# A change to a kernel

A Trainium2 kernel in raw Bass. Each change is traced through the code before it is run; then its result is given, and at the end why.

## The inputs

From the reference program:

~~~python
kernel_name = 'mk_conv_preact_d1_conv_nchw384_946706'
_drawn_inputs = setup_inputs
def setup_inputs(seed: int = 0):
    np.random.seed(seed)
    _w = jnp.asarray
    def _rec_inputs():
        import jax
        import jax.numpy as jnp
        _gk = jax.random.key(seed)
        x = -4.65e-05 + 0.9999 * jax.random.normal(jax.random.fold_in(_gk, 1), (32, 384, 64, 64), jnp.float32)
        return x
    x = _rec_inputs()
    def _L0_conv_setup():
        import jax, jax.numpy as jnp
        from jax import lax
        import numpy as np
        H, W = (64, 64)
        K = 5
        SIGMA = 0.5
        CHAN_PER_POS = 8
        INIT_STRIDE = 16
        BATCH = 32
        def _num_offsets(h, w, s):
            ny = (h - s) // s * 2 + 1
            nx = (w - s) // s * 2 + 1
            return (ny, nx, ny * nx - 1)
        def _displace(x, off_int):
            _, _, _, h, w = x.shape
            def shift_one(xp, dxy):
                dx, dy = (dxy[0], dxy[1])
                ys = jnp.arange(h) - dy
                xs = jnp.arange(w) - dx
                ym = (ys >= 0) & (ys < h)
                xm = (xs >= 0) & (xs < w)
                ysc = jnp.clip(ys, 0, h - 1)
                xsc = jnp.clip(xs, 0, w - 1)
                out = xp[:, :, ysc][:, :, :, xsc]
                return out * (ym[:, None] & xm[None, :]).astype(xp.dtype)
            return jax.vmap(shift_one, in_axes=(1, 0), out_axes=1)(x, off_int)
        key = jax.random.key(seed)
        k1, k2 = jax.random.split(key)
        ny, nx, npos = _num_offsets(H, W, INIT_STRIDE)
        C = npos * CHAN_PER_POS
        x = jax.random.normal(k1, (BATCH, C, H, W), dtype=jnp.float32)
        offs = []
        for ih in range(-(ny // 2), ny // 2 + 1):
            for iw in range(-(nx // 2), nx // 2 + 1):
                if ih == 0 and iw == 0:
                    continue
                offs.append([iw * INIT_STRIDE, ih * INIT_STRIDE])
        offset = jnp.asarray(np.array(offs, dtype=np.float32))
        offset = offset + jax.random.uniform(k2, offset.shape, dtype=jnp.float32, minval=-0.4, maxval=0.4)
        return {'x': x, 'offset': offset}
    _L0_conv_all = _L0_conv_setup()
    _L0_conv_in = {k: v for k, v in _L0_conv_all.items() if k in ('offset', )}
    del _L0_conv_all
    return {
        "x": x,
        "L0_conv_offset": _L0_conv_in["offset"],
    }
def setup_inputs(seed=0):
    import zlib
    import numpy as np
    out = dict(_drawn_inputs(seed))
    spreads = {}
    factors = {}
    for name, (base, spread) in spreads.items():
        noise = np.random.default_rng([zlib.crc32(name.encode()), seed]).standard_normal(out[name].shape)
        drawn = base * np.exp(spread * noise) if base else spread * noise
        out[name] = jnp.asarray(drawn.astype(out[name].dtype))
    for name, factor in factors.items():
        out[name] = (out[name] * factor).astype(out[name].dtype)
    return out
~~~

## The kernel

This version passes the check below.

~~~python
import concourse.bass as bass
from concourse import mybir
from contextlib import ExitStack
F32 = mybir.dt.float32
F16 = mybir.dt.float16
I32 = mybir.dt.int32
ALU = mybir.AluOpType
ACT = mybir.ActivationFunctionType
AX = mybir.AxisListType
BATCH, CH, HW = 32, 384, 64
P = 128
POSITIONS = 48
B = 2
LANES = 4
R = 4
BLOCKS = HW // R
SUPER = 24
NSUPER = CH // SUPER
Q = SUPER // LANES
POS = 3
QP = Q // POS
GROUPS = 2
QG = Q // GROUPS
ROW = R * HW
STEP = Q * ROW
HALF = QG * ROW
CHUNK = HALF // 2
STEPS = BATCH // B
TOTAL = NSUPER * STEPS
SLOTS = 16
QUAD = 4
AHEAD = 10
DRAIN = 3
KINDS = R + 1
TAPS = 5
EPS = 1e-5
ROUND = 12582912.0
FAR = 200.0
def displaced_conv(nc: bass.Bass, x: bass.AP, offset: bass.AP, out: bass.AP):
    def tiled(a):
        return a.rearrange("(m b) (s q a) (h r) w -> m b s (a h) q (r w)", b=B, s=NSUPER, q=Q, a=LANES, r=R)
    x_t, out_t = tiled(x), tiled(out)
    off_row = offset.rearrange("(o p) k -> o (p k)", o=1)
    with ExitStack() as ctx:
        def sb(name, shape, dt=F32):
            return ctx.enter_context(nc.sbuf_tensor(name, shape, dt))
        def sem(name):
            return ctx.enter_context(nc.semaphore(name))
        xin = sb("xin", [P, SLOTS, Q, ROW])
        norm = sb("norm", [P, 2, R, Q * HW])
        norm_hi = sb("norm_hi", [P, 2, R, Q * HW], F16)
        norm_lo = sb("norm_lo", [P, 2, R, Q * HW], F16)
        y = sb("y", [P, 2, POS, R, LANES, 32])
        stats = sb("stats", [P, 4, 2, 2 * GROUPS, 6])
        both = sb("both", [P, 2, QUAD * GROUPS, 3])
        mean_sq = sb("mean_sq", [P, 2, QUAD * GROUPS])
        minus_mean = sb("minus_mean", [P, 2, QUAD * GROUPS])
        inner = sb("inner", [P, 2, QUAD * GROUPS])
        spread = sb("spread", [P, 2, QUAD * GROUPS])
        var = sb("var", [P, 2, QUAD * GROUPS])
        rstd = sb("rstd", [P, 2, QUAD * GROUPS])
        bias = sb("bias", [P, 2, QUAD * GROUPS])
        mhalf = sb("mhalf", [P, QUAD * GROUPS])
        ones = sb("ones", [P, P])
        next_hi = sb("next_hi", [P, POS, R, P], F16)
        next_lo = sb("next_lo", [P, POS, R, P], F16)
        ay_hi = sb("ay_hi", [P, POS, R, P], F16)
        ay_lo = sb("ay_lo", [P, POS, R, P], F16)
        ax = sb("ax", [P, POS, HW])
        lane_i = sb("lane_i", [P, 1], I32)
        lane = sb("lane", [P, 1])
        half_lane = sb("half_lane", [P, 1])
        low_a = sb("low_a", [P, 1])
        low = sb("low", [P, 1])
        image = sb("image", [P, 1])
        same = sb("same", [P, B])
        back = sb("back", [P, 1])
        column_i = sb("column_i", [P, P // B, B], I32)
        column = sb("column", [P, P // B, B])
        grid_i = sb("grid_i", [P, KINDS, HW], I32)
        grid = sb("grid", [P, KINDS, HW])
        src_i = sb("src_i", [P, KINDS], I32)
        src = sb("src", [P, KINDS])
        off = sb("off", [P, POSITIONS, 2])
        offc = sb("offc", [P, POSITIONS, 2])
        rnd_a = sb("rnd_a", [P, POSITIONS, 2])
        rnd = sb("rnd", [P, POSITIONS, 2])
        sub = sb("sub", [P, POSITIONS, 2])
        tap = sb("tap", [P, TAPS, POSITIONS * 2])
        tap_sq = sb("tap_sq", [P, TAPS, POSITIONS * 2])
        tap_e = sb("tap_e", [P, TAPS, POSITIONS * 2])
        tap_sum = sb("tap_sum", [P, POSITIONS, 2])
        tap_inv = sb("tap_inv", [P, POSITIONS, 2])
        shift5 = sb("shift5", [P, POSITIONS, KINDS])
        sub5 = sb("sub5", [P, POSITIONS, KINDS])
        inv5 = sb("inv5", [P, POSITIONS, KINDS])
        place5 = sb("place5", [P, POSITIONS, KINDS])
        ok_lo = sb("ok_lo", [P, POSITIONS, KINDS])
        ok_hi = sb("ok_hi", [P, POSITIONS, KINDS])
        valid5 = sb("valid5", [P, POSITIONS, KINDS])
        gain5 = sb("gain5", [P, POSITIONS, KINDS])
        t_int = sb("t_int", [P, POS, KINDS, HW])
        t_full = sb("t_full", [P, POS, KINDS, HW])
        t_isq = sb("t_isq", [P, POS, KINDS, HW])
        t_fsq = sb("t_fsq", [P, POS, KINDS, HW])
        t_exp = sb("t_exp", [P, POS, KINDS, HW])
        t_msk = sb("t_msk", [P, POS, KINDS, HW])
        t_val = sb("t_val", [P, POS, KINDS, HW])
        t_hi = sb("t_hi", [P, POS, R, HW], F16)
        t_lo = sb("t_lo", [P, POS, R, HW], F16)
        yp = ctx.enter_context(nc.psum_tensor("yp", [P, LANES, 512], F32))
        xp = ctx.enter_context(nc.psum_tensor("xp", [P, 4, 2, R * HW], F32))
        loaded = [sem(f"loaded{i}") for i in range(SLOTS)]
        stored = [sem(f"stored{i}") for i in range(SLOTS)]
        off_loaded = sem("off_loaded")
        bn_done = sem("bn_done")
        stats_ready = sem("stats_ready")
        stat_summed = sem("stat_summed")
        sums_ready = sem("sums_ready")
        small = sem("small")
        coef_ready = sem("coef_ready")
        norm_ready = sem("norm_ready")
        hi0_ready = sem("hi0_ready")
        hi1_ready = sem("hi1_ready")
        lo_ready = sem("lo_ready")
        y_done = sem("y_done")
        y_ready = sem("y_ready")
        x_done = sem("x_done")
        result_ready = sem("result_ready")
        consts = sem("consts")
        filled = sem("filled")
        shifts = sem("shifts")
        prep = sem("prep")
        taps_sq = sem("taps_sq")
        taps_exp = sem("taps_exp")
        dist_ready = sem("dist_ready")
        sq_ready = sem("sq_ready")
        exp_ready = sem("exp_ready")
        made = sem("made")
        t_hi_ready = sem("t_hi_ready")
        t_lo_ready = sem("t_lo_ready")
        next_hi_ready = sem("next_hi_ready")
        next_lo_ready = sem("next_lo_ready")
        mats_ready = sem("mats_ready")
        ax_ready = sem("ax_ready")
        block = ctx.enter_context(nc.Block())
        SMALLS = 6
        MADES = 2
        MATS = 2
        IOTAS = 2 * LANES + 1 + LANES + 2 * 2
        FILLS = 2
        ADDS = 2
        def run(step):
            def superblock(c, head=False, tail=False):
                for s in range(STEPS):
                    step(c, s, head, tail)
            superblock(0, head=True)
            with nc_engine[0].Fori(1, NSUPER - 1) as c:
                superblock(c)
            superblock(NSUPER - 1, tail=True)
        nc_engine = [None]
        @block.sync
        def _(sync):
            sync.dma_start(off[:, :, :], off_row.to_broadcast([P, 2 * POSITIONS])).then_inc(off_loaded, 16)
            def load(c, s):
                for b in range(B):
                    sync.dma_start(xin[b:P:B, s], x_t[s, b, c]).then_inc(loaded[s], 16)
            def store(c, s):
                for b in range(B):
                    sync.dma_start(out_t[s, b, c], xin[b:P:B, s]).then_inc(stored[s], 16)
            def body(c, head=False, tail=False):
                for s in range(STEPS):
                    sync.wait_ge(result_ready, ADDS * (STEPS * c + s + 2))
                    store(c, s)
                    back_s = (s - DRAIN) % SLOTS
                    if s >= DRAIN and not tail:
                        sync.wait_ge(stored[back_s], 16 * B * (c + 1))
                        load(c + 1, back_s)
                    if s < DRAIN and not head:
                        sync.wait_ge(stored[back_s], 16 * B * c)
                        load(c, back_s)
            for s in range(SLOTS):
                load(0, s)
            body(0, head=True)
            with sync.Fori(1, NSUPER - 1) as c:
                body(c)
            body(NSUPER - 1, tail=True)
            for s in range(SLOTS):
                sync.wait_ge(stored[s], 16 * B * NSUPER)
        @block.gpsimd
        def _(pool):
            nc_engine[0] = pool
            for a in range(LANES):
                rows = slice(32 * a, 32 * a + 32)
                pool.iota(grid_i[rows, 0:R, :], pattern=[[1, R], [-1, R], [-R, BLOCKS]], base=0,
                          channel_multiplier=R // B).then_inc(consts, 1)
                pool.iota(src_i[rows, 0:R], pattern=[[1, R]], base=0, channel_multiplier=R // B).then_inc(consts, 1)
                pool.iota(lane_i[rows], pattern=[[0, 1]], base=0, channel_multiplier=1).then_inc(consts, 1)
            pool.wait_ge(consts, 3 * LANES)
            pool.iota(column_i[:], pattern=[[0, P // B], [1, B]], base=0, channel_multiplier=0).then_inc(consts, 1)
            pool.wait_ge(consts, 3 * LANES + 1)
            for q in range(QP):
                rows = slice(64 * q, 64 * q + 64)
                pool.iota(grid_i[rows, R:KINDS, :], pattern=[[0, 1], [-1, HW]], base=0,
                          channel_multiplier=1).then_inc(consts, 1)
                pool.iota(src_i[rows, R:KINDS], pattern=[[0, 1]], base=0, channel_multiplier=1).then_inc(consts, 1)
            pool.wait_ge(consts, IOTAS)
            pool.memset(mhalf[:, :], -0.5).then_inc(filled, 1)
            def distances(c):
                if c is 0:
                    pool.wait_ge(shifts, 1)
                else:
                    pool.wait_ge(mats_ready, MATS * c)
                at = bass.ds(POS * c, POS)
                pool.tensor_tensor(t_int[:], grid[:, None, :, :].to_broadcast([P, POS, KINDS, HW]),
                                   shift5[:, at, :].unsqueeze(3).to_broadcast([P, POS, KINDS, HW]),
                                   ALU.add).then_inc(dist_ready, 1)
                pool.wait_ge(dist_ready, 2 * c + 1)
                pool.tensor_tensor(t_full[:], t_int[:],
                                   sub5[:, at, :].unsqueeze(3).to_broadcast([P, POS, KINDS, HW]),
                                   ALU.add).then_inc(dist_ready, 1)
            def low_matrices(c):
                pool.wait_ge(t_hi_ready, c + 1)
                pool.tensor_tensor(t_lo[:], t_val[:, :, 0:R], t_hi[:], ALU.subtract).then_inc(t_lo_ready, 1)
            def square_means(pair, j):
                pool.wait_ge(bn_done, 2 * GROUPS * 2 * (pair + 1))
                means = stats[:, j].rearrange("p t g s -> p (t g) s")
                pool.tensor_tensor(means[:, :, 0:6:3], means[:, :, 1:6:3], means[:, :, 1:6:3],
                                   ALU.mult).then_inc(stats_ready, 1)
            def coefficients(quad, v):
                mean = both[:, v, :, 1]
                pool.wait_ge(sums_ready, 2 * (quad + 1))
                pool.tensor_tensor(mean_sq[:, v], mean, mean, ALU.mult).then_inc(small, 1)
                pool.tensor_scalar(minus_mean[:, v], mean, -1.0, 0.0, ALU.mult, ALU.add).then_inc(small, 1)
                pool.tensor_scalar(inner[:, v], both[:, v, :, 2], 2.0 / CHUNK, EPS, ALU.mult,
                                   ALU.add).then_inc(small, 1)
                pool.wait_ge(small, SMALLS * quad + 3)
                pool.tensor_tensor(spread[:, v], inner[:, v], both[:, v, :, 0], ALU.add).then_inc(small, 1)
                pool.wait_ge(small, SMALLS * quad + 4)
                pool.tensor_tensor(var[:, v], spread[:, v], mean_sq[:, v], ALU.subtract).then_inc(small, 1)
                pool.wait_ge(small, SMALLS * quad + 5)
                pool.tensor_tensor(rstd[:, v], var[:, v], mhalf[:, :], ALU.pow).then_inc(small, 1)
                pool.wait_ge(small, SMALLS * quad + 6)
                pool.tensor_tensor(bias[:, v], minus_mean[:, v], rstd[:, v], ALU.mult).then_inc(coef_ready, 1)
            def low_part(t, v, g, first=False):
                if g == 0:
                    pool.wait_ge(hi0_ready, t + 1)
                    if not first:
                        pool.wait_ge(y_done, t - 1)
                else:
                    pool.wait_ge(hi1_ready, t + 1)
                    pool.wait_ge(norm_ready, GROUPS * (t + 1))
                cols = slice(QG * HW * g, QG * HW * (g + 1))
                pool.tensor_tensor(norm_lo[:, v, :, cols], norm[:, v, :, cols], norm_hi[:, v, :, cols],
                                   ALU.subtract).then_inc(lo_ready, 1)
            distances(0)
            square_means(0, 0)
            square_means(1, 1)
            coefficients(0, 0)
            low_matrices(0)
            square_means(2, 2)
            square_means(3, 3)
            for g in range(GROUPS):
                low_part(0, 0, g, first=True)
            def step(c, s, head, tail):
                t, quad = STEPS * c + s, QUAD * c + s // QUAD
                more = not (tail and s == STEPS - 1)
                for g in range(GROUPS):
                    if more:
                        low_part(t + 1, (s + 1) % 2, g, first=head and s == 0)
                if s % QUAD == 1 and not (tail and s // QUAD + 1 >= STEPS // QUAD):
                    coefficients(quad + 1, (s // QUAD + 1) % 2)
                if s % 2 == 0 and not (tail and s // 2 + 4 >= STEPS // 2):
                    square_means(STEPS // 2 * c + s // 2 + 4, s // 2 % 4)
                if not tail:
                    if s == 3:
                        distances(c + 1)
                    if s == 8:
                        low_matrices(c + 1)
            run(step)
        @block.vector
        def _(dve):
            nc_engine[0] = dve
            n = [0]
            def own(ins):
                n[0] += 1
                ins.then_inc(prep, 1)
            def settle():
                dve.wait_ge(prep, n[0])
            def tsc(o, i, s1, s2, op0, op1):
                own(nc.vector.tensor_scalar(o, i, s1, s2, op0, op1))
            def shift_and_fraction():
                dve.wait_ge(consts, IOTAS)
                own(nc.vector.tensor_copy(lane[:], lane_i[:]))
                own(nc.vector.tensor_copy(column[:], column_i[:]))
                own(nc.vector.tensor_copy(grid[:], grid_i[:]))
                own(nc.vector.tensor_copy(src[:], src_i[:]))
                settle()
                tsc(half_lane[:], lane[:], 0.5, -0.25, ALU.mult, ALU.add)
                settle()
                tsc(low_a[:], half_lane[:], ROUND, 0.0, ALU.add, ALU.add)
                settle()
                tsc(low[:], low_a[:], -ROUND, 0.0, ALU.add, ALU.add)
                settle()
                own(nc.vector.scalar_tensor_tensor(out=image[:], in0=low[:], scalar=-2.0, in1=lane[:],
                                                   op0=ALU.mult, op1=ALU.add))
                settle()
                own(nc.vector.tensor_copy(same[:, 1:2], image[:]))
                tsc(same[:, 0:1], image[:], -1.0, 1.0, ALU.mult, ALU.add)
                tsc(back[:], image[:], -float(R // B), 0.0, ALU.mult, ALU.add)
                settle()
                nc.vector.tensor_scalar(ones[:].rearrange("p (n b) -> p n b", b=B), column[:], image[:, 0:1],
                                        1.0 / 256, ALU.is_equal, ALU.mult).then_inc(filled, 1)
                tsc(grid[:, 0:R], grid[:, 0:R], back[:, 0:1], 0.0, ALU.add, ALU.add)
                tsc(src[:, 0:R], src[:, 0:R], back[:, 0:1], 0.0, ALU.add, ALU.add)
                dve.wait_ge(off_loaded, 16)
                tsc(offc[:], off[:], FAR, -FAR, ALU.min, ALU.max)
                settle()
                tsc(rnd_a[:], offc[:], ROUND, 0.0, ALU.add, ALU.add)
                settle()
                tsc(rnd[:], rnd_a[:], -ROUND, 0.0, ALU.add, ALU.add)
                settle()
                own(nc.vector.tensor_tensor(sub[:], offc[:], rnd[:], ALU.subtract))
                for kind in range(KINDS):
                    own(nc.vector.tensor_copy(shift5[:, :, kind], rnd[:, :, 1 if kind < R else 0]))
                settle()
                for kind in range(KINDS):
                    own(nc.vector.tensor_copy(sub5[:, :, kind], sub[:, :, 1 if kind < R else 0]))
                for k in range(TAPS):
                    tsc(tap[:, k, :], sub[:].rearrange("p n k -> p (n k)"), float(k - TAPS // 2), 0.0, ALU.add, ALU.add)
                settle()
                nc.vector.engine_nop().then_inc(shifts, 1)
                nc.vector.engine_nop().then_inc(taps_sq, 1)
            def all_gains():
                own(nc.vector.tensor_tensor(place5[:], shift5[:],
                                            src[:, None, :].to_broadcast([P, POSITIONS, KINDS]), ALU.add))
                settle()
                tsc(ok_lo[:], place5[:], 0.0, 0.0, ALU.is_ge, ALU.add)
                tsc(ok_hi[:], place5[:], float(HW - 1), 0.0, ALU.is_le, ALU.add)
                dve.wait_ge(taps_exp, 1)
                own(nc.vector.tensor_reduce(tap_sum[:].rearrange("p n k -> p (n k)"),
                                            tap_e[:].rearrange("p t m -> p m t"), AX.X, ALU.add))
                settle()
                own(nc.vector.reciprocal(tap_inv[:], tap_sum[:]))
                own(nc.vector.tensor_tensor(valid5[:], ok_lo[:], ok_hi[:], ALU.mult))
                settle()
                for kind in range(KINDS):
                    own(nc.vector.tensor_copy(inv5[:, :, kind], tap_inv[:, :, 1 if kind < R else 0]))
                settle()
                own(nc.vector.tensor_tensor(gain5[:], valid5[:], inv5[:], ALU.mult))
                settle()
            def values(c):
                dve.wait_ge(exp_ready, c + 1)
                if c is not 0:
                    dve.wait_ge(ax_ready, c)
                nc.vector.scalar_tensor_tensor(out=t_msk[:].rearrange("p a k w -> p (a k w)"),
                                               in0=t_isq[:].rearrange("p a k w -> p (a k w)"), scalar=4.0,
                                               in1=t_exp[:].rearrange("p a k w -> p (a k w)"),
                                               op0=ALU.is_le, op1=ALU.mult).then_inc(made, 1)
                dve.wait_ge(made, MADES * c + 1)
                nc.vector.tensor_tensor(t_val[:], t_msk[:],
                                        gain5[:, bass.ds(POS * c, POS), :].unsqueeze(3).to_broadcast([P, POS, KINDS, HW]),
                                        ALU.mult).then_inc(made, 1)
            def fill_low(c):
                dve.wait_ge(t_lo_ready, c + 1)
                if c is not 0:
                    dve.wait_ge(mats_ready, MATS * c)
                for b in range(B):
                    nc.vector.tensor_scalar(next_lo[:].rearrange("p n r (m b) -> p (n r m) b", b=B)[:, :, b],
                                            t_lo[:].rearrange("p n r m -> p (n r m)"), same[:, b:b + 1], 0.0,
                                            ALU.mult, ALU.add).then_inc(next_lo_ready, 1)
            def swap_rows(c):
                if c is not 0:
                    dve.wait_ge(y_done, STEPS * c)
                dve.wait_ge(next_lo_ready, B * (c + 1))
                nc.vector.tensor_copy(ay_lo[:], next_lo[:]).then_inc(mats_ready, 1)
                dve.wait_ge(next_hi_ready, B * (c + 1))
                nc.vector.tensor_copy(ay_hi[:], next_hi[:]).then_inc(mats_ready, 1)
            def swap_columns(c):
                dve.wait_ge(made, MADES * (c + 1))
                if c is not 0:
                    dve.wait_ge(x_done, ADDS * STEPS * c)
                nc.vector.tensor_copy(ax[:], t_val[:, :, R, :]).then_inc(ax_ready, 1)
            def statistics(c, s, t, g, pair=None):
                if g == 0:
                    dve.wait_ge(loaded[s], 16 * B * (c + 1))
                if pair is not None:
                    dve.wait_ge(stat_summed, pair - 3)
                for h in range(2):
                    nc.vector.bn_stats(stats[:, s // 2 % 4, s % 2, 2 * g + h, :],
                                       xin[:, s, QG * g:QG * (g + 1)].rearrange("p q f -> p (q f)")
                                       [:, CHUNK * h:CHUNK * (h + 1)]).then_inc(bn_done, 1)
            def sums(pair, j):
                n = 2 * GROUPS
                dve.wait_ge(stat_summed, pair + 1)
                nc.vector.tensor_reduce(both[:, j // 2, n * (j % 2):n * (j % 2 + 1)],
                                        xp[:, 3, 1, 0:n * 12].rearrange("p (n e f) -> p n f e", e=4, f=3),
                                        AX.X, ALU.add).then_inc(sums_ready, 1)
            def high_part(t, v, quad, cv, i, first=False):
                dve.wait_ge(coef_ready, quad + 1)
                if not first:
                    dve.wait_ge(y_done, t - 1)
                    dve.wait_ge(lo_ready, GROUPS * (t - 1))
                col = GROUPS * i + 1
                cols = slice(QG * HW, 2 * QG * HW)
                nc.vector.tensor_scalar(norm_hi[:, v, :, cols].rearrange("p r (q w) -> p q r w", w=HW),
                                        xin[:, t_slot[0], QG:].rearrange("p q (r w) -> p q r w", w=HW),
                                        rstd[:, cv, col:col + 1], bias[:, cv, col:col + 1],
                                        ALU.mult, ALU.add).then_inc(hi1_ready, 1)
            t_slot = [0]
            def add_x(t, s, part):
                dve.wait_ge(x_done, ADDS * t + part + 1)
                if part == 0:
                    at = xin[:, s, 0:4, :].rearrange("p (k h) f -> p h k f", h=QP)
                    nc.vector.tensor_tensor(at, xp[:, 0:2], at, ALU.add).then_inc(result_ready, 1)
                else:
                    at = xin[:, s, 4:6, :]
                    nc.vector.tensor_tensor(at, xp[:, 2:4, 0], at, ALU.add).then_inc(result_ready, 1)
            shift_and_fraction()
            for s in range(QUAD):
                for g in range(GROUPS):
                    statistics(0, s, s, g)
            sums(0, 0)
            sums(1, 1)
            all_gains()
            values(0)
            swap_columns(0)
            fill_low(0)
            swap_rows(0)
            for s in range(QUAD, 2 * QUAD):
                for g in range(GROUPS):
                    statistics(0, s, s, g)
            t_slot[0] = 0
            high_part(0, 0, 0, 0, 0, first=True)
            for s in range(2 * QUAD, AHEAD):
                for g in range(GROUPS):
                    statistics(0, s, s, g, pair=4 if g == 0 and s == 2 * QUAD else None)
            sums(2, 2)
            sums(3, 3)
            nc.vector.engine_nop().then_inc(result_ready, ADDS)
            def step(c, s, head, tail):
                t, quad = STEPS * c + s, QUAD * c + s // QUAD
                start = head and s == 0
                far = (s + AHEAD) % STEPS
                c_far = c + (s + AHEAD) // STEPS
                more = not (tail and s + AHEAD >= STEPS)
                s_old = (s - 1) % SLOTS
                if not (tail and s == STEPS - 1):
                    nxt = (s + 1) % STEPS
                    t_slot[0] = nxt
                    high_part(t + 1, nxt % 2, QUAD * c + (s + 1) // QUAD, nxt // QUAD % 2, nxt % QUAD, start)
                if more:
                    statistics(c_far, far, t + AHEAD, 0, STEPS // 2 * c + (s + AHEAD) // 2 if far % 2 == 0 else None)
                if s == STEPS - 1 and not tail:
                    swap_rows(c + 1)
                if s % 2 == 1 and not (tail and s // 2 + 4 >= STEPS // 2):
                    sums(STEPS // 2 * c + s // 2 + 4, s // 2 % 4)
                if not start:
                    add_x(t - 1, s_old, 0)
                if more:
                    statistics(c_far, far, t + AHEAD, 1)
                if not start:
                    add_x(t - 1, s_old, 1)
                if s == 0 and not head:
                    swap_columns(c)
                if not tail:
                    if s == 6:
                        values(c + 1)
                    if s == 10:
                        fill_low(c + 1)
            run(step)
            for part in range(ADDS):
                add_x(TOTAL - 1, STEPS - 1, part)
        @block.scalar
        def _(act):
            nc_engine[0] = act
            act.wait_ge(taps_sq, 1)
            nc.scalar.activation(tap_sq[:], tap[:], ACT.Square).then_inc(taps_sq, 1)
            act.wait_ge(taps_sq, 2)
            nc.scalar.activation(tap_e[:], tap_sq[:], ACT.Exp, scale=-2.0).then_inc(taps_exp, 1)
            def squares(c):
                act.wait_ge(dist_ready, 2 * c + 2)
                nc.scalar.activation(t_isq[:], t_int[:], ACT.Square).then_inc(sq_ready, 1)
                nc.scalar.activation(t_fsq[:], t_full[:], ACT.Square).then_inc(sq_ready, 1)
                act.wait_ge(sq_ready, 2 * c + 2)
                nc.scalar.activation(t_exp[:], t_fsq[:], ACT.Exp, scale=-2.0).then_inc(exp_ready, 1)
            def high_matrices(c):
                act.wait_ge(made, MADES * (c + 1))
                nc.scalar.activation(t_hi[:], t_val[:, :, 0:R], ACT.Copy).then_inc(t_hi_ready, 1)
            def fill_high(c, part):
                if part == 0:
                    act.wait_ge(t_hi_ready, c + 1)
                    if c is not 0:
                        act.wait_ge(mats_ready, MATS * c)
                nc.scalar.activation(next_hi[:].rearrange("p n r (m b) -> p (n r m) b", b=B)[:, :, part],
                                     t_hi[:].rearrange("p n r m -> p (n r m)"), ACT.Identity,
                                     scale=same[:, part:part + 1]).then_inc(next_hi_ready, 1)
            def normalise(t, s, quad, g, first):
                if g == 0:
                    act.wait_ge(coef_ready, quad + 1)
                    if not first:
                        act.wait_ge(lo_ready, GROUPS * (t - 1))
                cv, col = s // QUAD % 2, GROUPS * (s % QUAD) + g
                cols = slice(QG * HW * g, QG * HW * (g + 1))
                nc.scalar.activation(norm[:, s % 2, :, cols].rearrange("p r (q w) -> p q r w", w=HW),
                                     xin[:, s, QG * g:QG * (g + 1)].rearrange("p q (r w) -> p q r w", w=HW),
                                     ACT.Identity, bias=bias[:, cv, col:col + 1],
                                     scale=rstd[:, cv, col:col + 1]).then_inc(norm_ready, 1)
            def high_part(t, s, first):
                act.wait_ge(norm_ready, GROUPS * t + 1)
                if not first:
                    act.wait_ge(y_done, t - 1)
                cols = slice(0, QG * HW)
                nc.scalar.activation(norm_hi[:, s % 2, :, cols], norm[:, s % 2, :, cols],
                                     ACT.Copy).then_inc(hi0_ready, 1)
            def copy_y(t, v, first):
                act.wait_ge(y_done, t + 1)
                if not first:
                    act.wait_ge(x_done, ADDS * (t - 1))
                nc.scalar.activation(y[:, v].rearrange("p k r a m -> p a (k r) m"),
                                     yp[:, :, 0:POS * P].rearrange("p a (n m) -> p a n m", m=32),
                                     ACT.Copy).then_inc(y_ready, 1)
            squares(0)
            high_matrices(0)
            act.wait_ge(filled, FILLS)
            for part in range(B):
                fill_high(0, part)
            normalise(0, 0, 0, 0, True)
            high_part(0, 0, True)
            normalise(0, 0, 0, 1, True)
            def step(c, s, head, tail):
                t = STEPS * c + s
                start = head and s == 0
                nxt = (s + 1) % STEPS
                q_next = QUAD * c + (s + 1) // QUAD
                if not (tail and s == STEPS - 1):
                    normalise(t + 1, nxt, q_next, 0, start)
                    high_part(t + 1, nxt, start)
                    normalise(t + 1, nxt, q_next, 1, start)
                copy_y(t, s % 2, head and s <= 1)
                if not tail:
                    if s == 4:
                        squares(c + 1)
                    if s == 7:
                        high_matrices(c + 1)
                    if 9 <= s < 9 + B:
                        fill_high(c + 1, s - 9)
            run(step)
        @block.tensor
        def _(pe):
            def sum_stats(pair, j, t=None):
                pe.wait_ge(stats_ready, pair + 1)
                if t is not None:
                    pe.wait_ge(result_ready, ADDS * (t + 1))
                if pair is not 0:
                    pe.wait_ge(sums_ready, pair)
                nc.tensor.matmul(xp[:, 3, 1, 0:2 * GROUPS * 12], ones[:, :],
                                 stats[:, bass.ds(j, 1)].rearrange("p v t g s -> p (v t g s)"),
                                 start=True, stop=True).then_inc(stat_summed, 1)
            def y_products(t, v, first=False):
                pe.wait_ge(lo_ready, GROUPS * (t + 1))
                if not first:
                    pe.wait_ge(y_ready, t)
                for k in range(POS):
                    pairs = [(w, m, r) for r in range(R)
                             for w, m in ((norm_hi, ay_hi), (norm_hi, ay_lo), (norm_lo, ay_hi))]
                    for n, (w, m, r) in enumerate(pairs):
                        for a in range(LANES):
                            rows = slice(32 * a, 32 * a + 32)
                            last = nc.tensor.matmul(yp[:, a, P * k:P * (k + 1)], w[rows, v, r, P * k:P * (k + 1)],
                                                    m[rows, k, r, :], start=(n == 0), stop=(n == len(pairs) - 1))
                last.then_inc(y_done, 1)
            def x_products(t, v, pair=None):
                pe.wait_ge(y_ready, t + 1)
                pe.wait_ge(result_ready, ADDS * t + 1)
                for k in range(POS):
                    if k == 2:
                        pe.wait_ge(result_ready, ADDS * (t + 1))
                        if pair is not None:
                            pe.wait_ge(sums_ready, pair + 1)
                    for r in range(R):
                        for h in range(2):
                            rows = slice(64 * h, 64 * h + 64)
                            last = nc.tensor.matmul(xp[:, 2 * (k // 2) + h, k % 2, HW * r:HW * (r + 1)],
                                                    y[rows, v, k, r].rearrange("p a m -> p (a m)"), ax[rows, k],
                                                    start=True, stop=True)
                    if k > 0:
                        last.then_inc(x_done, 1)
            def two_steps(c, i, j, first=False, more=True):
                t = STEPS * c + 2 * i
                pair = STEPS // 2 * c + i + 4 if more else None
                pe.wait_ge(mats_ready, MATS * (c + 1))
                y_products(t, 0, first)
                if not first:
                    x_products(t - 1, 1)
                y_products(t + 1, 1)
                if more:
                    sum_stats(pair, j, t)
                pe.wait_ge(ax_ready, c + 1)
                x_products(t, 0, pair)
            pe.wait_ge(filled, FILLS)
            sum_stats(0, 0)
            for j in range(1, 4):
                sum_stats(j, j)
            two_steps(0, 0, 0, first=True)
            with pe.Fori(1, 4) as j:
                two_steps(0, j, j)
            with pe.Fori(0, 4) as j:
                two_steps(0, j + 4, j)
            with pe.Fori(1, NSUPER - 1) as c:
                with pe.Fori(0, 2) as h:
                    with pe.Fori(0, 4) as j:
                        two_steps(c, 4 * h + j, j)
            with pe.Fori(0, 4) as j:
                two_steps(NSUPER - 1, j, j)
            with pe.Fori(0, 4) as j:
                two_steps(NSUPER - 1, j + 4, j, more=False)
            x_products(TOTAL - 1, 1)
_INS = ["x", "L0_conv_offset"]
def kernel(**inputs):
    import numpy as _np
    import concourse.bacc as _bacc
    from concourse import mybir as _mybir
    from concourse.bass_utils import run_bass_kernel_spmd as _run
    nc = _bacc.Bacc("TRN2", target_bir_lowering=False, num_devices=1)
    arrays, args = {}, []
    for name in _INS:
        a = _np.ascontiguousarray(inputs[name])
        arrays[f"in_{name}_dram"] = a
        args.append(nc.dram_tensor(f"in_{name}_dram", a.shape, _mybir.dt.from_np(a.dtype), kind="ExternalInput").ap())
    args.append(nc.dram_tensor("out_dram", (BATCH, CH, HW, HW), F32, kind="ExternalOutput").ap())
    displaced_conv(nc, *args)
    r = _run(nc, [arrays], core_ids=[0])
    return r.results[0]["out_dram"]
~~~

## The check

Each version is built for the chip and then run in the instruction-level simulator with its race detector on. The run must end, and the outputs must be finite and agree with the reference within bounds. A version can fail by a data race, a semaphore race, a deadlock, NaN or inf, wrong values, a read of memory that it has not written, or a refusal by the build. The simulator fills memory that was never written with NaN and refuses most reads of bytes that still belong to an earlier tile. The race detector takes semaphore waits and drains, with what follows from them, as order. Queue order serves between TensorE's matmuls and transposes, except in the row-tile case below; on another engine it does not order a compute instruction's write after an earlier compute instruction's read, whatever the distance. It also counts as data races, when nothing orders them, two engines on one PSUM bank and 32-partition quadrant, reads included; two matmuls from different row tiles of one tiling mode into one bank and quadrant; and two Pool instructions in which different Q7 cores both read or both write the same 16 partitions, the cores being counted from each operand's start partition. A wait on an engine's compute instruction covers its earlier compute instructions. Most reads of SBUF or PSUM bytes last written under another tensor's name are refused, padding included.

## Change 1, to the kernel above

~~~diff
--- before.py
+++ after.py
@@ -265,13 +265,13 @@
             def step(c, s, head, tail):
                 t, quad = STEPS * c + s, QUAD * c + s // QUAD
                 more = not (tail and s == STEPS - 1)
+                if s % 2 == 0 and not (tail and s // 2 + 4 >= STEPS // 2):
+                    square_means(STEPS // 2 * c + s // 2 + 4, s // 2 % 4)
                 for g in range(GROUPS):
                     if more:
                         low_part(t + 1, (s + 1) % 2, g, first=head and s == 0)
                 if s % QUAD == 1 and not (tail and s // QUAD + 1 >= STEPS // QUAD):
                     coefficients(quad + 1, (s // QUAD + 1) % 2)
-                if s % 2 == 0 and not (tail and s // 2 + 4 >= STEPS // 2):
-                    square_means(STEPS // 2 * c + s // 2 + 4, s // 2 % 4)
                 if not tail:
                     if s == 3:
                         distances(c + 1)
@@ -410,7 +410,7 @@
             t_slot = [0]
             def add_x(t, s, part):
                 dve.wait_ge(x_done, ADDS * t + part + 1)
-                if part == 0:
+                if part == 1:
                     at = xin[:, s, 0:4, :].rearrange("p (k h) f -> p h k f", h=QP)
                     nc.vector.tensor_tensor(at, xp[:, 0:2], at, ALU.add).then_inc(result_ready, 1)
                 else:
@@ -453,8 +453,6 @@
                     statistics(c_far, far, t + AHEAD, 0, STEPS // 2 * c + (s + AHEAD) // 2 if far % 2 == 0 else None)
                 if s == STEPS - 1 and not tail:
                     swap_rows(c + 1)
-                if s % 2 == 1 and not (tail and s // 2 + 4 >= STEPS // 2):
-                    sums(STEPS // 2 * c + s // 2 + 4, s // 2 % 4)
                 if not start:
                     add_x(t - 1, s_old, 0)
                 if more:
@@ -463,6 +461,8 @@
                     add_x(t - 1, s_old, 1)
                 if s == 0 and not head:
                     swap_columns(c)
+                if s % 2 == 0 and not (tail and s // 2 + 4 >= STEPS // 2):
+                    sums(STEPS // 2 * c + s // 2 + 4, s // 2 % 4)
                 if not tail:
                     if s == 6:
                         values(c + 1)
@@ -551,17 +551,24 @@
             def sum_stats(pair, j, t=None):
                 pe.wait_ge(stats_ready, pair + 1)
                 if t is not None:
-                    pe.wait_ge(result_ready, ADDS * (t + 1))
+                    pe.wait_ge(result_ready, ADDS * t + 1)
                 if pair is not 0:
                     pe.wait_ge(sums_ready, pair)
                 nc.tensor.matmul(xp[:, 3, 1, 0:2 * GROUPS * 12], ones[:, :],
                                  stats[:, bass.ds(j, 1)].rearrange("p v t g s -> p (v t g s)"),
                                  start=True, stop=True).then_inc(stat_summed, 1)
-            def y_products(t, v, first=False):
+            def y_products(t, v, first=False, pair=None, column_set=None):
                 pe.wait_ge(lo_ready, GROUPS * (t + 1))
                 if not first:
                     pe.wait_ge(y_ready, t)
                 for k in range(POS):
+                    if k == POS - 1:
+                        if not first:
+                            pe.wait_ge(result_ready, ADDS * t)
+                        if pair is not None:
+                            pe.wait_ge(sums_ready, pair + 1)
+                        if column_set is not None:
+                            pe.wait_ge(ax_ready, column_set)
                     pairs = [(w, m, r) for r in range(R)
                              for w, m in ((norm_hi, ay_hi), (norm_hi, ay_lo), (norm_lo, ay_hi))]
                     for n, (w, m, r) in enumerate(pairs):
@@ -570,19 +577,13 @@
                             last = nc.tensor.matmul(yp[:, a, P * k:P * (k + 1)], w[rows, v, r, P * k:P * (k + 1)],
                                                     m[rows, k, r, :], start=(n == 0), stop=(n == len(pairs) - 1))
                 last.then_inc(y_done, 1)
-            def x_products(t, v, pair=None):
-                pe.wait_ge(y_ready, t + 1)
-                pe.wait_ge(result_ready, ADDS * t + 1)
-                for k in range(POS):
-                    if k == 2:
-                        pe.wait_ge(result_ready, ADDS * (t + 1))
-                        if pair is not None:
-                            pe.wait_ge(sums_ready, pair + 1)
+            def x_products(v):
+                for k in (2, 0, 1):
                     for r in range(R):
-                        for h in range(2):
-                            rows = slice(64 * h, 64 * h + 64)
-                            last = nc.tensor.matmul(xp[:, 2 * (k // 2) + h, k % 2, HW * r:HW * (r + 1)],
-                                                    y[rows, v, k, r].rearrange("p a m -> p (a m)"), ax[rows, k],
+                        for h, m in ((0, 0), (1, 0), (0, 1), (1, 1)):
+                            rows, outs = slice(64 * h, 64 * h + 64), slice(64 * m, 64 * m + 64)
+                            last = nc.tensor.matmul(xp[outs, 2 * (k // 2) + h, k % 2, HW * r:HW * (r + 1)],
+                                                    y[rows, v, k, r].rearrange("p a m -> p (a m)")[:, outs], ax[rows, k],
                                                     start=True, stop=True)
                     if k > 0:
                         last.then_inc(x_done, 1)
@@ -592,12 +593,11 @@
                 pe.wait_ge(mats_ready, MATS * (c + 1))
                 y_products(t, 0, first)
                 if not first:
-                    x_products(t - 1, 1)
-                y_products(t + 1, 1)
+                    x_products(1)
                 if more:
-                    sum_stats(pair, j, t)
-                pe.wait_ge(ax_ready, c + 1)
-                x_products(t, 0, pair)
+                    sum_stats(pair, j, None if first else t)
+                y_products(t + 1, 1, False, pair, c + 1)
+                x_products(0)
             pe.wait_ge(filled, FILLS)
             sum_stats(0, 0)
             for j in range(1, 4):
@@ -615,7 +615,9 @@
                 two_steps(NSUPER - 1, j, j)
             with pe.Fori(0, 4) as j:
                 two_steps(NSUPER - 1, j + 4, j, more=False)
-            x_products(TOTAL - 1, 1)
+            pe.wait_ge(y_ready, TOTAL)
+            pe.wait_ge(result_ready, ADDS * TOTAL)
+            x_products(1)
 _INS = ["x", "L0_conv_offset"]
 def kernel(**inputs):
     import numpy as _np
~~~

### Trace

1. The hunks, in order.
- Pool `step`: `square_means` moves ahead of `low_part` and `coefficients`. Touches `stats`, `bn_done`, `stats_ready`.
- `add_x`: the part test flips. Part 0 now adds `xp[:, 2:4, 0]` to `xin` q 4:6, and part 1 adds `xp[:, 0:2]` to q 0:4.
- DVE `step`: `sums` moves from odd s, before `add_x`, to even s, after `add_x` part 1 and `swap_columns`.
- `sum_stats`: the wait drops from `ADDS * (t + 1)` to `ADDS * t + 1`.
- `y_products`: gains waits on `result_ready`, `sums_ready` and `ax_ready` before k=2.
- `x_products`: loses all waits, takes k in order 2, 0, 1, and splits the output into two 64-partition halves.
- `two_steps`: `sum_stats` moves before the second `y_products`, and the `ax_ready` wait goes inside it.
- Tail: explicit `y_ready` and `result_ready` waits.

2. Do the `add_x` parts match the new k order? `if k > 0: last.then_inc(x_done, 1)` fires after k=2, then after k=1. Part 0 waits for `2t+1`, so k=2 (xp banks 2 and 3, half 0) is complete, and those are the places it reads. Part 1 waits for `2t+2`, so k=0 and k=1 (banks 0 and 1) are complete. The view `(k h)` to `h k` over q 0:4 is unchanged. The final loop over parts uses the same mapping, and the sync store waits for both parts. The pairing holds.

3. Geometry of the split matmul. The stationary operand is `y[rows, v, k, r]` flattened to [64,128], then `[:, outs]`, giving [64,64]. The moving operand is `ax[rows, k]`, [64,64]. The output is `xp[outs, ...]`, 64 partitions starting at 0 or 64, with 64 columns. Output partition 64m+i gets stationary column 64m+i, as before. The Trainium skill's TensorE tiling text has the row tile follow the operands' SBUF start and the column tile follow the output's start; 0 and 64 are both legal. Every matmul is its own start/stop group on its own columns, so clearing bits elsewhere in the bank loses no sum. No value changes.

4. Do different row tiles meet in one bank and quadrant? The bank is `2 * (k // 2) + h`: h=0 uses banks 0 and 2, h=1 uses banks 1 and 3, in every k and every step. The two m values share a row tile and write different quadrants. `y_products` writes yp bank a with row tile a only. No such pair of one tiling mode arises.

5. Inputs of `x_products(1)`, for step t-1. `y_products(t, 0)` waits `y_ready >= t`, so `copy_y(t-1)` is done. At its k=2 it waits `result_ready >= 2t`. The counter starts with 2 from `engine_nop`, so `add_x(t')` complete means 2t'+4; 2t is `add_x(t-2)` complete. All four xp banks have then been read. For t=2 the value 4 means `add_x(0)`. The matrix is `ax` of the old superblock when i=0: `swap_columns(c)` waits `x_done >= 32c`, every x product through 16c-1, so it cannot overwrite early. Closed.

6. Inputs of `x_products(0)`, for step t. `y_products(t+1, 1, False, pair, c+1)` waits `y_ready >= t+1`, `result_ready >= 2(t+1)` (`add_x(t-1)` complete), `sums_ready >= pair+1` and `ax_ready >= c+1`. At t=0 these are 1, 2, 5 and 1. The 2 comes from the nop and the 1 from the prologue's `swap_columns(0)`. All are waited for before the k=2 y products, which precede the x products on the PE.

7. Bank 3 is shared by k=2, h=1 (half 0) and the statistics sum (half 1). Can `sum_stats` collide with a DVE read? It comes after `x_products(t-1)` and waits `result_ready >= 2t+1`, the part 0 add of t-1, whose read covers banks 2 and 3. That also orders it behind the row-tiled writes of bank 3. Part 1 may still be reading banks 0 and 1, which `sum_stats` does not touch. `sums_ready >= pair` covers the previous `sums` read. With `first`, the result wait is absent, but no x product exists yet and `sums_ready >= 4` is waited for. The later k=2 write follows `sums_ready >= pair+1` from step 6. In the `more=False` half no sum exists, and the last one, pair 8*23+7, was waited for earlier. The bank is safe.

8. Counts of `sums`. DVE at even s issues pair 8c+s/2+4, j=s/2%4; PE at i=s/2 issues the same pair with slot i%4. In the tail s=0,2,4,6 gives four sums, matching PE's four `more=True` trips. At c=0, s=0 the pair is 4, following prologue pairs 0..3. No missing increment.

9. Is there a cycle, now that `y_products(t+1)` waits for `sums`? Take even t.
- `y_products(t)` needs `add_x(t-2)`, from DVE step t-1. Then x(t-1) runs.
- DVE step t runs `high_part(t+1)` (needs y_done t), then part 0, then statistics g=1, then part 1. `swap_columns` at s=0 needs only x(t-1) and DVE's own earlier `values(c)`.
- PE `sum_stats` needs part 0 and `stats_ready`. DVE `sums` then completes, and y(t+1) k=2 goes on.

At s=15 `swap_rows(c+1)` waits for y(t), t odd. That needs `add_x(t-2)` and the sums of step 14, both already done on DVE, plus `low_part(t)` from pool step t-1. ACT's `copy_y(t)` needs x(t-2), already issued. No cycle.

10. Pool's earlier `square_means`. At even s it waits `bn_done >= 8(pair+1)`, steps through t+9. At t=0 this is 40, ten prologue steps of four. At t=16 it needs DVE step 15's statistics g=1, behind `swap_rows(1)` and `add_x(14, 0)`. These need y(15) and x(14), whose `low_part(15)` ran in pool step 14. No dependence on `low_part(t+1)`, which now follows. The reused slot is protected by `statistics`, which waits `stat_summed >= pair-3` before writing.

11. `sums` runs one step earlier: is `both` overwritten before `coefficients` reads it? At step s it writes for quad 4c+s//4+2, the half last read by `coefficients(4c+s//4)`. DVE's `high_part(t+1)` in the same step first waits `coef_ready` at least 4c+s//4+1. At t=0 that is 1, after `coefficients(0, 0)`. The reverse demand, pool s=5 wanting `sums_ready >= 6`, is met by DVE steps 0 and 2. Pool s=13 is met by steps 8 and 10.

12. Lost transitive order? `add_x` overwrites xin slots read earlier by ACT normalise and by DVE itself. `x_done` of that step follows `y_ready`, hence `y_done`, `lo_ready`, `hi1_ready` and `norm_ready`. `copy_y` reuses y after `x_done >= 2(t-1)`, both increments of x(t-2). The tail waits for `y_ready` TOTAL and `result_ready` 2*TOTAL, that is `add_x(TOTAL-2)`, before the last products. Nothing is left unordered.

13. No fault found. The riskiest new access is the `sum_stats` write into bank 3 while `add_x(t-1)` is only half done; `pe.wait_ge(result_ready, ADDS * t + 1)`, with part 0 now being the half that reads banks 2 and 3, closes it. The forecast is a pass, with some residue for the 64x64 tiling.

Verdict before the run: it passes the check (chance of passing: 88 in 100).

### Result

The version passed the check. It also gave the right result on a Trainium2 chip.

## Why change 1 passed

A near version failed with a data race:

~~~text
PsumBankConflict: PSUM bank conflict (core 0): PE WRITE(xp) and the earlier DVE READ(xp) both use PSUM bank 6, partitions 0-31, and nothing orders them: the earlier instruction is DVE instruction #2077 and engine PE is only synchronized with DVE instructions through #2076.
Prior Instruction I-2356 : DVE TensorTensor wait:S[x_done]>=509 out=[dt.float32@xin_set+22528:[[24576, 128], [1, 512]]] in=[dt.float32@xp_set+1024:[[2048, 128], [512, 2], [1, 256]], dt.float32@xin_set+22528:[[24576, 128], [1, 512]]] op=AluOpType.add  update:S[result_ready]++1
[cut]
~~~

From that version to this one:

~~~diff
--- before.py
+++ after.py
@@ -617,4 +617,5 @@
                 two_steps(NSUPER - 1, j + 4, j, more=False)
             pe.wait_ge(y_ready, TOTAL)
+            pe.wait_ge(result_ready, ADDS * TOTAL)
             x_products(1)
 _INS = ["x", "L0_conv_offset"]
~~~

The likeliest break is xp reuse after `x_products` lost its own waits. Inside the loops, `pe.wait_ge(result_ready, ADDS * t)` in the next `y_products` protects it. The last product, t=255, has no later `y_products`. Before it, `y_products(255)` waited only for 510, which is `add_x(253)` complete, because the opening `engine_nop` adds 2 and `add_x(t)` ends at 2t+4.

The message names DVE #2077, waiting `x_done` >= 509 = 2*254+1. It reads xp from element 1024, so it is `add_x(254)` part 0 on `xp[:, 2:4, 0]`. With yp in banks 0 to 3, bank 6 is xp index 2, which the k=2 products write first. PE knew DVE only through #2076, which fits part 1 of `add_x(253)`. `y_ready` >= 256 does not help: `copy_y(255)` waits `x_done` >= 508, which orders no DVE add of step 254.

The added `pe.wait_ge(result_ready, ADDS * TOTAL)` asks for 512, both parts of `add_x(254)`, and orders the write after the read. The rule is the checker's bank rule, shown in the message; the Trainium skill's PSUM page also makes overlapping access by two engines to one bank and quadrant a collision.

The trace in hindsight. The forecast was right. Steps 5 to 7 decided it by tracing each xp bank to its `result_ready` count, and step 12 closed the tail with `add_x(TOTAL-2)`, the very add the near version left unordered.

Step 7 is false in "pair 8*23+7": `NSUPER` is 384/24 = 16, so c is 15 and the last pair is 8*15+7 = 127. Its conclusion, that the last sum was waited for earlier, stands.

The pass, in the simulator and on a chip, settles the residue in step 13 for the 64x64 tiling. No step rested on left-out lines.

To carry over. When a wait moves out of a consumer into the next loop stage, check the last call after the loop, where no next stage runs, and count whether the explicit waits there reach the final reader of each PSUM bank.
